# A change to a kernel

A Trainium2 kernel in raw Bass. Each change is traced through the code before it is run; then its result is given, and at the end why.

## The inputs

From the reference program:

~~~python
kernel_name = 'mk_conv_seq_d2_conv_nchw128_4f1c5e'
~~~

The reference program's inputs, by name, type and shape:

~~~text
x: float32 [4, 128, 64, 64]
L0_conv_norm_w: float32 [128]
L0_conv_norm_b: float32 [128]
L0_conv_qkv_w: float32 [384, 128]
L0_conv_qkv_b: float32 [384]
L0_conv_proj_w: float32 [128, 128]
L0_conv_proj_b: float32 [128]
L1_conv_w1: float32 [128, 128, 3, 3]
L1_conv_g1: float32 [128]
L1_conv_b1: float32 [128]
L1_conv_w_off: float32 [18, 128, 3, 3]
L1_conv_b_off: float32 [18]
L1_conv_w2: float32 [128, 128, 3, 3]
L1_conv_g2: float32 [128]
L1_conv_b2: float32 [128]
~~~

## The kernel

This version passes the check below. Parts that the changes do not touch are left out, as marked.

~~~python
import math
import concourse.bass as bass
from concourse import mybir
from contextlib import ExitStack
F32 = mybir.dt.float32
F16 = mybir.dt.float16
I32 = mybir.dt.int32
ALU = mybir.AluOpType
ACT = mybir.ActivationFunctionType
AX = mybir.AxisListType
B, C, HH, WW = 4, 128, 64, 64
N = HH * WW
NG_SIZE = C // 32
EPS = 1e-5
NCH = N // 512
# ... lines 16 to 19 left out
KT = CH // 128
# ... lines 21 to 25 left out
TAPS = 9
NOFF = 2 * TAPS
OPEN = 64
TW = 4
GROUPS = B * N // 128
GPI = N // 128
HALF = 16
NHALF = GROUPS // HALF
WR = TW + 2 + 2 * 2
WC = 12
KW = WR * WC
REACH = 2.0
SY = 2 * 6 + 1
SX = 2 * 5 + 1
PASSES = SY * SX
SLOTS = WW // TW + 2
PITCH = TW * SLOTS
GUARD = 64
IMG_ROWS = HH + 2
ROWS = 448
ZREP = ROWS * PITCH * 2 * C // (128 * 768)
NBUF = 4
# ... lines 48 to 55 left out
W_ALL = W_2 + TAPS * C
H_2 = 3 * C
H_ALL = H_2 + TAPS * C
Q_STEP = {0: 1, 2: 2, 3: 3}
K_ID, K_GRP, K_JR = 0, 128, 256
# ... lines 61 to 76 stand in the diff
    with ctx:
        def sem(name):
            return ctx.enter_context(nc.semaphore(name))
        def sb_in(scope, name, shape, dt):
            return scope.enter_context(nc.sbuf_tensor(name, shape, dt))
        WF = sb_in(ctx, "weights_f32", [128, W_ALL], F32)
        WH = sb_in(ctx, "weights_hi", [128, H_ALL], F16)
        WL = sb_in(ctx, "weights_lo", [128, H_ALL], F16)
# ... lines 85 to 91 stand in the diff
        l0 = ExitStack()
        XIN = sb_in(l0, "x_image", [128, N], F32)
        HNh = sb_in(l0, "h_hi", [128, N], F16)
        HNl = sb_in(l0, "h_lo", [128, N], F16)
        Qh = sb_in(l0, "q_hi", [128, 2, N], F16)
# ... lines 97 to 101 left out
        P = sb_in(l0, "probs", [128, CPT, CH], F32)
# ... lines 103 to 115 left out
        ST6 = sb_in(l0, "gn_stats", [128, NCH, 6], F32)
        l0.close()
        l1 = ExitStack()
        Y = sb_in(l1, "y1_then_z", [128, B, N], F32)
        OFF = sb_in(l1, "offsets", [128, B * 32, NOFF], F32)
# ... lines 121 to 135 stand in the diff
        VH = sb_in(l1e, "conv1_in_hi", [128, 4, HH + 2, WW // 2], F16)
        VL = sb_in(l1e, "conv1_in_lo", [128, 4, HH + 2, WW // 2], F16)
# ... lines 138 to 148 stand in the diff
        SOh = sb_in(l1b, "sampled_hi", [128, 2, TAPS, 128], F16)
        SOl = sb_in(l1b, "sampled_lo", [128, 2, TAPS, 128], F16)
        l1b.close()
        l1c = ExitStack()
# ... lines 153 to 155 left out
        PS = ctx.enter_context(nc.psum_tensor("psum", [128, 8, 512], F32))
        s_w = sem("weights_loaded")
        s_wb = sem("conv_weights_loaded")
        s_wc = sem("conv_weights_split")
        s_xq = [sem(f"first_image_loaded{i}") for i in range(4)]
        s_k = sem("constants_loaded")
        s_kl = sem("late_constants_loaded")
        s_zf = sem("zero_rows_stored")
        s_open = sem("opened")
        s_set = sem("setup_steps")
        s_wh = sem("weights_hi_ready")
        s_ws = sem("weights_ready")
        s_bp = sem("bias_product")
        s_pz = sem("pool_cleared")
        s_x = sem("image_loaded")
        s_tr = [sem(f"probs_dma_transposed{i}") for i in range(CPT)]
        s_xr = [sem(f"residual_loaded{i}") for i in range(2)]
        s_xo = [sem(f"x1_stored{i}") for i in range(2)]
# ... lines 174 to 179 stand in the diff
            gn="gn_steps", gs="gn_stats_ready", gp="gn_product", rs="gn_rstd", h32="h_affine", hh="h_hi_ready", hl="h_lo_ready",
            qkv="qkv_product", evh="qkv_hi_ready", evl="qkv_lo_ready",
            S="scores", mx="chunk_max", nb="exp_bias_ready", exp="chunk_exp", nm="row_max", al="factor_ready", ph="probs_hi_ready", pl="probs_lo_ready",
            T="probs_transposed", hi="probsT_hi_ready", lo="probsT_lo_ready",
            av="values", oc="values_added", rc="sum_inverse_ready", on="attn_rows_ready", ft="attn_transposed", x1="x1_ready",
            wg="conv1_w_steps", vf="conv1_in_ready", chi="conv1_in_hi_ready", clo="conv1_in_lo_ready", cv="conv1", m1="conv1_copied",
            eo="conv1_pair_ready", ye="y1_ready", bs="y1_stats",
            hA="h1_ready", hp="h1_split", of="offset_conv", oe="offset_rows_ready", ot="offset_transposed",
            ocp="offset_copied", xt="h1_transposed", xth="h1T_hi_ready", xe="h1T_ready",
# ... lines 189 to 200 stand in the diff
            return nc.Fori(start, end, engines=[eng.engine], hint_back_edge=True)
        block = ctx.enter_context(nc.Block())
        @block.sync
        def _(sp):
# ... lines 205 to 207 left out
            sp.dma_start(CN[:, :], consts[:, 0:K_LO]).then_inc(s_k, 16)
# ... lines 209 to 238 left out
            with sp.Fori(0, B) as b:
                for rb in range(NCH):
                    after(sp, "vf", b * NCH + (rb - 3))
                    rows = x1_dram[b, :, 512 * rb:512 * rb + 512].rearrange("c (r w) -> c r w", w=WW)
                    sp.dma_start(XC[:, rb % 4, :, 1:WW + 1], rows).then_inc(s_xc[rb % 4], 16)
                    if rb < 7:
# ... lines 245 to 247 left out
                        sp.dma_start(zeros[:, zs, :], ZT[:, None, :].to_broadcast([128, ZREP // 28, 768])).then_inc(s_zf, 16)
            sp.dma_start(CL[:, :], consts[:, K_LO:K_ALL]).then_inc(s_kl, 16)
            sp.wait_ge(s_zf, 16 * 28)
            for b in range(B):
                for rb in range(NCH):
                    after(sp, "xe", b * NCH + (rb + 1))
                    for r in range(TW):
# ... lines 255 to 279 stand in the diff
                sp.dma_start(FX[:, i, :], x1_dram[i // 4, :, 1024 * (i % 4):1024 * (i % 4) + 1024]).then_inc(s_fx[i // 4], 16)
            for i in range(4 * B):
                after(sp, "fa", i + 1)
                sp.dma_start(out[i // 4, :, 1024 * (i % 4):1024 * (i % 4) + 1024], FX[:, i, :]).then_inc(s_fo, 16)
            sp.wait_ge(s_fo, 4 * B * 16)
        @block.gpsimd
        def _(po):
            for k in s:
                po.sem_inc(s[k], OPEN)
            for k in s_xo + s_xs + s_tr:
                po.sem_inc(k, OPEN)
            po.sem_inc(s_open, 1)
# ... lines 292 to 299 left out
            for c in range(NCH):
                xc = XIN[:, 512 * c:512 * c + 512]
                po.tensor_scalar(xc, xc, SM[:, 16:17], SM[:, 18:19], ALU.mult, ALU.add).then_inc(s["h32"], 1)
            po.wait_ge(s_wb, 16)
            woff = WF[:, W_OFF:W_1].rearrange("p (k o) -> p k o", k=TAPS)
            po.tensor_scalar(OW[:, 0, :, 0:NOFF], woff, 1.0, None, ALU.mult).then_inc(s_wc, 1)
            po.tensor_scalar(WH[:, H_2:H_ALL], WF[:, W_2:W_ALL], 1.0, None, ALU.mult).then_inc(s_wc, 1)
# ... lines 307 to 348 left out
            po.memset(XC[:, :, :, WW + 1:WW + 2], 0.0).then_inc(s_pz, 1)
            for t in (VH, VL):
                po.memset(t[:, :, 0, :], 0.0)
                po.memset(t[:, :, HH + 1, :], 0.0).then_inc(s_pz, 1)
            po.memset(ZT[:, :], 0.0).then_inc(s_pz, 1)
            po.wait_ge(s_pz, 5)
            def conv1_in(b, rb):
# ... lines 356 to 362 left out
                po.tensor_tensor(VF[:, rb % 4, 3, :, :], ends[1][:, 1], ends[1][:, 0], ALU.subtract).then_inc(s["vf"], 1)
# ... lines 364 to 366 left out
            for t in (PDh, PDl):
                po.memset(t[:, 0, :], 0.0)
                po.memset(t[:, HH + 1, :], 0.0)
                po.memset(t[:, 1:HH + 1, 0:1], 0.0)
# ... lines 371 to 381 stand in the diff
                    po.tensor_tensor(HX[:, hb, :, :, :],
                                     CN[:, K_JR:K_JC].rearrange("p (k j) -> p k j", k=TAPS)[:, None, :, :].to_broadcast([128, HALF, TAPS, WR]),
                                     OFF[:, bass.ds(q0, HALF), 0:TAPS][:, :, :, None].to_broadcast([128, HALF, TAPS, WR]),
                                     ALU.subtract).then_inc(s["hd"], 1)
                else:
                    po.tensor_tensor(HY[:, hb, :, :, :],
                                     CN[:, K_JC:K_LO].rearrange("p (k j) -> p k j", k=TAPS)[:, None, :, :].to_broadcast([128, HALF, TAPS, WC]),
                                     OFF[:, bass.ds(q0, HALF), TAPS:NOFF][:, :, :, None].to_broadcast([128, HALF, TAPS, WC]),
                                     ALU.subtract).then_inc(s["hd"], 1)
            def interp(q, hb, g):
                after(po, "tt", q * 3 - 3)
                for a in range(WC // TW):
                    last = po.tensor_tensor(SS[:, g % 2, :, WR * TW * a:WR * TW * a + WR * TW].rearrange("p k (j x) -> p k j x", j=WR),
# ... lines 395 to 415 stand in the diff
        def _(act):
            act.wait_ge(s_open, 1)
            act.wait_ge(s_set, 2)
            act.activation(WH[:, 0:H_2], WF[:, 0:H_2], ACT.Copy).then_inc(s_wh, 1)
            def unit(b, t, par, j, scores, late2, late4, final, phase):
                U = b * CPI + t * CPT + j
                T_ = b * QT + t
                if final and j == 0:
                    after(act, "rc", T_ - 1)
                    after(act, "ft", T_ - 2)
                    act.activation(ON[:, :], ACC[:, par, 0:128], ACT.Copy, scale=RC[:, par, :]).then_inc(s["on"], 1)
# ... lines 427 to 430 left out
                if late2:
# ... lines 432 to 434 left out
                    act.activation(PTh[k][:, :, :].rearrange("p m q -> p (m q)"), PS[:, 4 + j % 2, 0:CH - 128 * DT[k]],
                                   ACT.Copy).then_inc(s["hi"], 1)
                if scores:
# ... lines 438 to 441 left out
                    act.activation(P[:, j, :], sc, ACT.Exp, bias=NB[:, par, j:j + 1]).then_inc(s["exp"], 1)
# ... lines 443 to 454 left out
            def qkv_hi(b, c, kind, bank):
# ... lines 456 to 459 left out
                else:
                    dst = (Qh, Kh)[kind][:, b % 2, 512 * c:512 * c + 512]
                    bias = SM[:, 2:3] if kind == 0 else vec(V_BK)
# ... lines 463 to 479 left out
            def conv1_copy(m, rb):
                after(act, "cv", m + 1)
                after(act, "eo", 2 * m - 2)
                act.activation(S1[:, rb % 2, :], PS[:, 2 * (rb % 4) + 1, 0:256], ACT.Copy).then_inc(s["m1"], 1)
# ... lines 484 to 495 left out
            def h1_staged(m, par):
                after(act, "xt", m + 1)
                act.wait_ge(s_xs[par], (m - par) * 32 + OPEN)
                src = PS[:, 4 + par, :].rearrange("p (t c) -> p t c", c=C)
                act.activation(XS[:, par, :, 0:C], src, ACT.Copy).then_inc(s["xth"], 1)
            def offset_rows(m, par):
                after(act, "of", m + 1)
                after(act, "ot", m - 1)
                for y in range(2):
                    band = slice(256 * y, 256 * y + 256)
                    dst = OE[:, par, band].rearrange("p (t r x) -> p t r x", r=TW, x=TW)
                    src = PS[:, par, band].rearrange("p (r t x) -> p t r x", r=TW, x=TW)
                    last = act.activation(dst, src, ACT.Identity, bias=vec(V_BO))
                last.then_inc(s["oe"], 1)
            def offset_pixels(m, par):
# ... lines 511 to 517 stand in the diff
                        after(act, "hp", n - 3)
                        after(act, "xt", n - 3)
                        ys = Y[:, bass.ds(b, 1), 512 * rb:512 * rb + 512].rearrange("p a n -> p (a n)")
                        act.activation(HT[:, rb % 4, :], ys, ACT.Relu, scale=SM[:, 13:14], bias=SM[:, 15:16]).then_inc(s["hA"], 1)
                    if rb < NCH + 2 and (rb >= 2 or not first):
                        h1_staged(n - 2, rb % 2)
                    if rb < NCH + 3 and (rb >= 3 or not first):
# ... lines 525 to 538 stand in the diff
                    after(act, "mm", q * 3 - 3)
                src = PS[0:KW, i, 0:384].rearrange("p (k t x) -> p k t x", k=3, t=8)
                dst = STh[0:KW, g % 2, :, 3 * i:3 * i + 3, :].rearrange("p t k x -> p k t x")
                act.activation(dst, src, ACT.Copy).then_inc(s["th"], 1)
            def sampled(q, g, i):
                t0, nt = SECT[i]
                after(act, "mm", q * 3 + (i + 1))
                if i == 0:
                    after(act, "c2", q - 1)
# ... lines 548 to 578 stand in the diff
                    half_image(u * 2 + 2, 0, False, False)
# ... lines 580 to 585 stand in the diff
                act.activation(FX[:, i, :], FX[:, i, :], ACT.Relu, bias=SM[:, 25:26]).then_inc(s["fa"], 1)
        @block.vector
        def _(ve):
            step = [0]
            def link(ins):
                step[0] += 1
                ins.then_inc(s_set, 1)
                ve.wait_ge(s_set, step[0])
# ... lines 594 to 602 left out
            ve.tensor_tensor(SM[:, 3:4], PS[:, 7, 0:1], vec(V_BP), ALU.add).then_inc(s_ws, 1)
            ve.wait_ge(s_ws, 1)
            def unit(b, t, par, j, scores, late2, late4, final, phase):
                U = b * CPI + t * CPT + j
                T_ = b * QT + t
                if scores:
                    after(ve, "S", U + 1)
                    sc = PS[:, 2 * (j % 2):2 * (j % 2) + 2, :].rearrange("p a n -> p (a n)")
                    ve.tensor_reduce(NM[:, par, j:j + 1], sc, AX.X, ALU.max, negate=True).then_inc(s["mx"], 1)
# ... lines 612 to 628 left out
            def values_add(b, U, T_, par, j):
                after(ve, "av", U + 1)
                acc = ACC[:, par, 0:129]
                src = PS[:, 6 + j % 2, 0:129]
# ... lines 633 to 649 left out
            def gn_stats(b, c):
                if c % 2 == 0:
                    ve.wait_ge(s_xq[c // 2], 16)
                ins = ve.bn_stats(ST6[:, c, :], XIN[:, 512 * c:512 * c + 512])
# ... lines 654 to 764 left out
            lstep = [0]
            def l1(ins):
                lstep[0] += 1
                ins.then_inc(s["l1"], 1)
                after(ve, "l1", lstep[0])
# ... lines 770 to 773 left out
                after(ve, "l1p", sem_n)
# ... lines 775 to 782 left out
            def offset_finish(b, step):
                f0 = b * FIN
                od = OFF[:, bass.ds(b * GPI, GPI), :]
                if step == 0:
                    after(ve, "ocp", b * NCH + NCH)
                    ins = ve.tensor_tensor(od, od, low, ALU.max)
                elif step == 1:
                    after(ve, "fin", f0 + 1)
                    ins = ve.tensor_tensor(od, od, HIGH[:, :, :], ALU.min)
                else:
                    after(ve, "fin", f0 + 2)
                    ins = ve.tensor_reduce(SM[:, bass.ds(b + 48, 1)], od, AX.XY, ALU.max, apply_absolute_value=True)
                ins.then_inc(s["fin"], 1)
            def h1_split(b, rbs, first):
                for rb in rbs:
                    n = b * NCH + rb
                    if rb < NCH:
# ... lines 800 to 805 left out
                        ve.tensor_tensor(PDl[w], ht, PDh[w], ALU.subtract).then_inc(s["hp"], 1)
                    if rb >= 2 or not first:
                        after(ve, "xth", n - 1)
                        src = PS[:, 4 + rb % 2, :].rearrange("p (t c) -> p t c", c=C)
                        xs = XS[:, rb % 2, :, :]
                        ve.tensor_tensor(xs[:, :, C:2 * C], src, xs[:, :, 0:C], ALU.subtract).then_inc(s["xe"], 1)
# ... lines 812 to 815 left out
                h1_split(b, range(NCH), False)
            h1_split(B - 1, range(NCH, NCH + 2), False)
            for step in range(FIN):
                offset_finish(B - 1, step)
# ... lines 820 to 832 stand in the diff
                src = PS[0:KW, i, 0:384].rearrange("p (k t x) -> p k t x", k=3, t=8)
                hi = STh[0:KW, g % 2, :, 3 * i:3 * i + 3, :].rearrange("p t k x -> p k t x")
                lo = STl[0:KW, g % 2, :, 3 * i:3 * i + 3, :].rearrange("p t k x -> p k t x")
                ve.tensor_tensor(lo, src, hi, ALU.subtract).then_inc(s["tl"], 1)
            def sampled_lo(q, g, i):
                t0, nt = SECT[i]
                after(ve, "xh", q * 3 + (i + 1))
                src = PS[:, 3 + i, 0:144 * nt].rearrange("p (t k x) -> p t k x", t=nt, k=TAPS)
                hi = SOh[:, g % 2, :, 16 * t0:16 * (t0 + nt)].rearrange("p k (t x) -> p t k x", x=16)
                lo = SOl[:, g % 2, :, 16 * t0:16 * (t0 + nt)].rearrange("p k (t x) -> p t k x", x=16)
                ve.tensor_tensor(lo, src, hi, ALU.subtract).then_inc(s["xl"], 1)
            def z_add(q, h, g):
                after(ve, "c2", q + 1)
                band = yflat[:, bass.ds(h * (HALF * 128) + (g // 2) * 256, 256)].rearrange("p (r s t x) -> p s t r x", r=TW, s=2, t=8)
# ... lines 847 to 853 stand in the diff
                    ve.bn_stats(bs, yflat[:, bass.ds(h * (HALF * 128) + c * 512, 512)]).then_inc(s["bs"], 1)
                def half_image(h, gs, first):
                    q0 = n * GROUPS + h * HALF
                    for g in gs:
                        if g < HALF:
                            for i in range(3):
                                interp_lo(q0 + g, g, i)
                        if 3 <= g < HALF + 3:
                            z_add(q0 + (g - 3), h, g - 3)
                        elif g < 3 and not first:
                            z_add(q0 + (g - 3), h - 1, g - 3 + HALF)
                        if g <= HALF and (g or not first):
                            for i in range(3):
                                sampled_lo(q0 + (g - 1), (g + 1) % 2, i)
                        if g >= 4 and g % 4 == 3:
                            z_stats(h, g // 4 - 1)
                        elif g == 3 and not first:
                            z_stats(h - 1, 3)
# ... lines 872 to 878 stand in the diff
            assert lstep[0] == L1_AB2
            for i in range(4 * B):
                ve.wait_ge(s_fx[i // 4], 64)
                ve.scalar_tensor_tensor(FX[:, i, :], Y[:, i // 4, 1024 * (i % 4):1024 * (i % 4) + 1024], SM[:, 23:24],
                                        FX[:, i, :], ALU.mult, ALU.add).then_inc(s["fr"], 1)
        @block.tensor
        def _(pe):
# ... lines 886 to 891 left out
            pe.matmul(PS[:, 7, 0:1], WF[:, W_PROJ:W_PROJ + C], vec(V_BV), start=True, stop=True).then_inc(s_bp, 1)
            pe.matmul(PS[:, 6, 0:C], WF[:, 2 * C:3 * C], WF[:, W_PROJ:W_PROJ + C], start=True, stop=True).then_inc(s_bp, 1)
            pe.wait_ge(s_ws, 1)
            pe.wait_ge(s_k, 16)
            def scores_of(b, U, t, j):
# ... lines 897 to 899 left out
                for e in range(2):
                    ks = slice(CH * j + 512 * e, CH * j + 512 * e + 512)
                    last = three(PS[:, 2 * (j % 2) + e, :], Qh[:, p, qs], Ql[:, p, qs], Kh[:, p, ks], Kl[:, p, ks], True, True)
                last.then_inc(s["S"], 1)
            def transposes(U, j, bank):
                after(pe, "exp", U + 1)
                after(pe, "lo", U - 1)
                for m in range(DT[j], KT):
                    at = 128 * (m - DT[j])
                    last = pe.transpose(PS[:, bank, at:at + 128], P[:, j, 128 * m:128 * m + 128], ident)
                last.then_inc(s["T"], 1)
            def values(p, U, T_, j):
                after(pe, "lo", U + 1)
                after(pe, "oc", U - 1)
                for n in range(KT):
# ... lines 915 to 919 left out
                    dst = PS[:, 6 + j % 2, 0:129]
                    pe.matmul(dst, th, Vh[:, p, v, 0:129], start=n == 0, stop=False)
                    pe.matmul(dst[:, 0:128], th, Vl[:, p, v, :], start=False, stop=False)
                    last = pe.matmul(dst, tl, Vh[:, p, v, 0:129], start=False, stop=n == KT - 1)
# ... lines 924 to 961 left out
            def qkv(b, c, kind, bank):
# ... lines 963 to 965 left out
                if kind < 2:
                    w = slice(kind * C, kind * C + C)
                    last = three(PS[:, bank, :], WH[:, w], WL[:, w], HNh[:, cs], HNl[:, cs], True, True)
                else:
                    w = slice(2 * C, 3 * C)
                    for i in range(4):
                        m = slice(512 * c + 128 * i, 512 * c + 128 * i + 128)
                        last = three(PS[:, bank, 128 * i:128 * i + 128], HNh[:, m], HNl[:, m], WH[:, w], WL[:, w], True, True)
# ... lines 974 to 988 left out
            with repeat(pe, 0, B) as b:
                for rb in range(NCH):
                    after(pe, "clo", b * NCH + min(rb + 2, NCH))
                    after(pe, "ye", b * NCH + (rb - 3))
                    for v in (2, 3, 0, 1):
                        dst = PS[:, 2 * (rb % 4) + v // 2, 256 * (v % 2):256 * (v % 2) + 256]
                        for dx in range(3):
# ... lines 996 to 998 left out
                            last = three(dst, wh, wl, vh, vl, dx == 0, dx == 2)
# ... lines 1000 to 1005 left out
            def offset_image(b, rbs, first):
                for rb in rbs:
                    n = b * NCH + rb
                    if rb < NCH:
                        after(pe, "hA", n + 1)
                        after(pe, "xe", n - 1)
                        for r in range(TW):
                            src = HT[:, rb % 4, :].rearrange("p (i r) -> p r i", r=TW)[:, r, :]
                            last = pe.transpose(PS[:, 4 + rb % 2, 128 * r:128 * r + 128], src, ident)
                        last.then_inc(s["xt"], 1)
                        after(pe, "hp", b * NCH + min(rb + 2, NCH))
                        after(pe, "oe", n - 1)
                        for i in range(3 * TAPS):
                            k, term = divmod(i, 3)
                            dx, dy = divmod(k, 3)
                            win = (slice(None), slice(8 * rb + dx, 8 * rb + dx + 8), slice(dy, dy + WW))
                            g = 32 * (i % 4)
                            dst = PS[g:g + 32, rb % 2, :].rearrange("p (r w) -> p r w", w=WW)
                            last = pe.matmul(dst, OW[:, int(term == 1), k, :], (PDh, PDh, PDl)[term][win], start=i < 4,
                                             stop=i >= 3 * TAPS - 4, tile_position=(0, g))
                        last.then_inc(s["of"], 1)
                    if rb >= 2 or not first:
                        after(pe, "oe", n - 1)
                        after(pe, "ocp", n - 3)
                        for t in range(4):
                            tt = slice(128 * t, 128 * t + 128)
                            last = pe.matmul(PS[:, 2 + rb % 2, NOFF * t:NOFF * t + NOFF], OE[:, rb % 2, tt], CL[:, K_SEL - K_LO:K_ALL - K_LO], start=True, stop=True)
                        last.then_inc(s["ot"], 1)
            offset_image(0, range(NCH), True)
# ... lines 1035 to 1045 stand in the diff
                    after(pe, "tl", q * 3 + (i - 2))
                    for k in range(3):
                        last = pe.transpose(PS[0:KW, i, 128 * k:128 * k + 128], SS[:, g % 2, 3 * i + k, :], ident)
                    last.then_inc(s["tt"], 1)
            def sample(q, g, i):
# ... lines 1051 to 1054 left out
                for t in range(t0, t0 + nt):
                    xw = XW[0:KW, (g // 2) % NBUF, 8 * (g % 2) + t, :]
                    sh = STh[0:KW, g % 2, t, :, :].rearrange("p k x -> p (k x)")
                    sl = STl[0:KW, g % 2, t, :, :].rearrange("p k x -> p (k x)")
                    last = three(PS[:, 3 + i, 144 * (t - t0):144 * (t - t0) + 144], xw[:, 0:C], xw[:, C:2 * C], sh, sl, True, True)
                last.then_inc(s["mm"], 1)
            def conv2(q, g, dx):
                if dx == 0:
                    after(pe, "xl", q * 3 + 3)
                    after(pe, "z", q - 1)
                for k in range(3 * dx, 3 * dx + 3):
                    w = slice(H_2 + k * C, H_2 + k * C + C)
# ... lines 1067 to 1073 stand in the diff
                        q = hid * HALF + g
                        if g < HALF:
                            interp_transposes(q, g)
                        for i in range(3):
                            if g <= HALF and (g or not first):
                                p = (g - 1) % HALF
                                if i == 0 and p % 2 == 0:
                                    pe.wait_ge(s_ld[(p // 2) % NBUF], (hid * 2 + ((g - 1) // 8 + 1)) * 48)
                                sample(q - 1, p, i)
                            if g >= 2 or not first:
                                conv2(q - 2, g % 2, i)
                half_image(0, range(HALF), True)
# ... lines 1086 to 1091 stand in the diff
        return b * (3 * NCH) + 3 * c + kind
    return FIRST.index((c, kind)) if (c, kind) in FIRST else len(FIRST) + c - 1
def schedule(eng, unit, extra):
    def tile(b, t, par, phase):
        for j in range(CPT):
            first, past = b == 0 and phase == 0, phase is None
# ... lines 1098 to 1124 left out
def kernel(**inputs):
# ... lines 1126 to 1137 left out
    consts = np.zeros((128, K_ALL), np.float32)
# ... lines 1139 to 1143 left out
    jc = np.arange(WC)[None, None, :] - c[:, None, None] - dy[None, :, None] - 3
    consts[:, K_JR:K_JC] = jr.reshape(128, -1)
    consts[:, K_JC:K_LO] = jc.reshape(128, -1)
    q = np.arange(GPI)[None, :, None]
# ... lines 1148 to 1158 stand in the diff
    out = nc.dram_tensor("out", (B, C, HH, WW), F32, kind="ExternalOutput").ap()
    build(nc, aps["x"], aps["weights"], aps["consts"], out)
    r = run(nc, [arrays], core_ids=[0])
    return r.results[0]["out"]
~~~

## The check

Each version is built for the chip and then run in the instruction-level simulator with its race detector on. The run must end, and the outputs must be finite and agree with the reference within bounds. A version can fail by a data race, a semaphore race, a deadlock, NaN or inf, wrong values, a read of memory that it has not written, or a refusal by the build. The simulator fills memory that was never written with NaN and refuses most reads of bytes that still belong to an earlier tile.

## Change 1, to the kernel above

~~~diff
--- before.py
+++ after.py
@@ -61,16 +61,18 @@
 K_JC = K_JR + TAPS * WR
 K_LO = K_JC + TAPS * WC
 K_SH = K_LO + GPI * NOFF
-K_CA = K_SH + 2 * (PASSES + PASSES // 2)
-K_CB = K_CA + 6
-K_SEL = K_CB + 6
+K_CA = K_SH + 2 * (PASSES + 1)
+K_CB = K_CA + 3
+K_SEL = K_CB + 3
 K_ALL = K_SEL + NOFF
 GN_STEPS = 9
-L1_VAR1, L1_AB1, L1_MAX, L1_FLAG, L1_VAR2, L1_AB2 = 2, 5, 6, 9, 11, 14
+L1_VAR1, L1_AB1, L1_MAX, L1_VAR2, L1_AB2 = 2, 5, 6, 8, 11
+FLAG = 3
 FIN = 3
 def build(nc, x, weights, consts, out):
     x1_dram = nc.dram_tensor("x1_scratch", [B, C, N], F32, kind="Internal").ap()
     xt_dram = nc.dram_tensor("xt_scratch", [ROWS * PITCH, 2 * C], F16, kind="Internal").ap()
+    max_dram = nc.dram_tensor("largest_scratch", [128, 1], F32, kind="Internal").ap()
     out = out.rearrange("b c h w -> b c (h w)")
     x = x.rearrange("b c h w -> b c (h w)")
     ctx = ExitStack()
@@ -85,7 +87,7 @@
         CN = sb_in(ctx, "constants", [128, K_LO], F32)
         OW = sb_in(ctx, "offset_w", [128, 2, TAPS, 32], F16)
         SM = sb_in(ctx, "small", [128, 64], F32)
-        CNT = sb_in(ctx, "pass_counts", [1, 6], I32)
+        CNT = sb_in(ctx, "pass_counts", [1, 3], I32)
         WGh = sb_in(ctx, "conv1_w_hi", [128, 4, 3, C], F16)
         WGl = sb_in(ctx, "conv1_w_lo", [128, 4, 3, C], F16)
         ident = CN[:, K_ID:K_ID + 128]
@@ -121,15 +123,11 @@
         BS = sb_in(l1, "bn_stats", [128, B * NCH, 6], F32)
         CL = sb_in(l1, "late_constants", [128, K_ALL - K_LO], F32)
         XS = sb_in(l1, "xt_stage", [128, 2, 4, 2 * C], F16)
+        ZT = sb_in(l1, "zeros_f16", [128, 768], F16)
+        FLR = sb_in(l1, "largest_row", [1, 128], F32)
         l1a = ExitStack()
-        ZT = sb_in(l1a, "zeros_f16", [128, 768], F16)
-        HIGH = sb_in(l1a, "offset_high", [128, GPI, NOFF], F32)
         PDh = sb_in(l1a, "padded_hi", [128, HH + 2, WW + 2], F16)
         PDl = sb_in(l1a, "padded_lo", [128, HH + 2, WW + 2], F16)
-        l1d = ExitStack()
-        HT = sb_in(l1d, "h1_rows", [128, 4, 512], F32)
-        OE = sb_in(l1d, "offset_rows", [128, 2, 512], F32)
-        l1d.close()
         l1e = ExitStack()
         XC = sb_in(l1e, "x1_rows", [128, 4, 8, WW + 2], F32)
         VF = sb_in(l1e, "conv1_in", [128, 4, 4, 8, WW // 2], F32)
@@ -138,11 +136,16 @@
         S1 = sb_in(l1e, "conv1_copy", [128, 2, 256], F32)
         EO = sb_in(l1e, "conv1_pair", [128, 2, 2, 256], F32)
         l1e.close()
+        l1d = ExitStack()
+        HT = sb_in(l1d, "h1_rows", [128, 4, 512], F32)
+        OE = sb_in(l1d, "offset_rows", [128, 2, 512], F32)
+        HIGH = sb_in(l1d, "offset_high", [128, GPI, NOFF], F32)
+        XW = sb_in(l1d, "xt_windows", [128, NBUF, WW // TW, 2 * C], F16)
+        HX = sb_in(l1d, "row_hats", [128, 2, HALF, TAPS, WR], F32)
+        HY = sb_in(l1d, "col_hats", [128, 2, HALF, TAPS, WC], F32)
+        l1d.close()
         l1a.close()
         l1b = ExitStack()
-        XW = sb_in(l1b, "xt_windows", [128, NBUF, WW // TW, 2 * C], F16)
-        HX = sb_in(l1b, "row_hats", [128, 2, HALF, TAPS, WR], F32)
-        HY = sb_in(l1b, "col_hats", [128, 2, HALF, TAPS, WC], F32)
         SS = sb_in(l1b, "interp", [128, 2, TAPS, KW], F32)
         STh = sb_in(l1b, "interpT_hi", [128, 2, 8, TAPS, 16], F16)
         STl = sb_in(l1b, "interpT_lo", [128, 2, 8, TAPS, 16], F16)
@@ -174,6 +177,9 @@
         s_xc = [sem(f"rows_loaded{i}") for i in range(4)]
         s_xs = [sem(f"xt_stored{i}") for i in range(2)]
         s_ld = [sem(f"windows_loaded{i}") for i in range(NBUF)]
+        s_fs = sem("largest_stored")
+        s_go = sem("count_read")
+        s_fl = sem("largest_row_loaded")
         s_fx = [sem(f"final_loaded{i}") for i in range(B)]
         s_fo = sem("final_stored")
         names = dict(
@@ -189,12 +195,17 @@
             hd="distances", hb="distances_abs", hx="hats_ready", pr="interp_ready", fin="offset_steps", sh="pass_shift",
             tt="interp_transposed", th="interpT_hi_ready", tl="interpT_lo_ready", mm="sampled",
             xh="sampled_hi_ready", xl="sampled_lo_ready", c2="conv2", z="z_added", dsh="shift_steps",
-            l1="bn_steps", l1p="bn_rstd", fl="flag_product", fz="z_cleared", fr="final_sum", fa="final_relu")
+            l1="bn_steps", l1p="bn_rstd", fg="flag_steps", fz="z_cleared", fr="final_sum", fa="final_relu")
         s = {k: sem(v) for k, v in names.items()}
         def after(eng, key, count):
             eng.wait_ge(s[key], count + OPEN)
         def stored(eng, slot_sem, n):
             eng.wait_ge(slot_sem, n * 16 + OPEN)
+        def count_passes(eng, n, regs):
+            after(eng, "fg", n * FLAG + FLAG)
+            eng.sem_inc(s_go, 1)
+            for r, (col, most) in regs:
+                eng.reg_mov(r, eng.value_load(CNT[0:1, col:col + 1], min_val=1, max_val=most))
         def vec(i):
             return WF[:, i:i + 1]
         def repeat(eng, start, end):
@@ -255,25 +266,42 @@
                         slot = (b * IMG_ROWS + (GUARD + 8 * rb)) * PITCH + (1 + r * SLOTS)
                         dst = bass.AP(xt_dram.tensor, slot * (2 * C), [[PITCH * 2 * C, 8], [2 * C, WW // TW], [1, 2 * C]])
                         sp.dma_start(dst, XS[:, rb % 2, r, :]).then_inc(s_xs[rb % 2], 16)
-            for i in range(2):
-                stored(sp, s_xs[i], B * NCH * 2)
-            after(sp, "l1", L1_FLAG)
-            ny = sp.value_load(CNT[0:1, 2:3], min_val=1, max_val=SY)
-            nx = sp.value_load(CNT[0:1, 3:4], min_val=1, max_val=SX)
-            sy0 = sp.value_load(CNT[0:1, 4:5], min_val=0, max_val=SY // 2)
-            sx0 = sp.value_load(CNT[0:1, 5:6], min_val=0, max_val=SX // 2)
+            ry, rx = sp.alloc_register("passes_y"), sp.alloc_register("passes_x")
+            sp.reg_mov(ry, 1)
+            sp.reg_mov(rx, 1)
+            with sp.Fori(0, ry) as iy_:
+                iy = sp.snap(iy_, min_val=0, max_val=SY - 1)
+                with sp.Fori(0, rx) as ix_:
+                    ix = sp.snap(ix_, min_val=0, max_val=SX - 1)
+                    sy = sp.snap((iy + SY // 2) % SY, min_val=0, max_val=SY - 1)
+                    sx = sp.snap((ix + SX // 2) % SX, min_val=0, max_val=SX - 1)
+                    def windows(b, i):
+                        after(sp, "mm", (iy * SX + ix) * (3 * GROUPS) + b * (3 * GPI) + 6 * (i - (NBUF - 1)))
+                        row = sy * WR + b * IMG_ROWS + (GUARD + TW * i - 3 - WR * (SY // 2))
+                        slot = row * PITCH + sx * (WC // TW) + (0 - (WC // TW) * (SX // 2))
+                        for a in range(WC // TW):
+                            src = bass.AP(xt_dram.tensor, (slot + a) * (2 * C),
+                                          [[PITCH * 2 * C, WR], [SLOTS * 2 * C, TW], [1, WW // TW * 2 * C]])
+                            sp.dma_start(XW[WR * TW * a:WR * TW * a + WR * TW, i % NBUF, :, :], src).then_inc(s_ld[i % NBUF], 16)
+                    def image_windows(b, last):
+                        for i in range(2):
+                            stored(sp, s_xs[i], b * (NCH * 2) + NCH * 2)
+                            sp.sem_inc(s_go, 1)
+                        for i in range(HH // TW):
+                            if i == HH // TW - 1 and not last:
+                                stored(sp, s_xs[0], b * (NCH * 2) + (NCH * 2 + TW))
+                                sp.sem_inc(s_go, 1)
+                            windows(b, i)
+                    with sp.Fori(0, B - 1) as b:
+                        image_windows(b, False)
+                    n = iy * SX + ix
+                    after(sp, "l1", L1_MAX)
+                    sp.dma_start(max_dram, SM[:, 28:29]).then_inc(s_fs, 16)
+                    sp.wait_ge(s_fs, n * 16 + 16)
+                    sp.dma_start(FLR[:, :], max_dram.rearrange("p a -> a p")).then_inc(s_fl, 16)
+                    image_windows(B - 1, True)
+                    count_passes(sp, n, ((ry, (1, SY)), (rx, (2, SX))))
             npass = sp.value_load(CNT[0:1, 0:1], min_val=1, max_val=PASSES)
-            with sp.Fori(0, ny) as iy:
-                with sp.Fori(0, nx) as ix:
-                    with sp.Fori(0, B) as b:
-                        for i in range(HH // TW):
-                            after(sp, "mm", (iy * SX + ix) * (3 * GROUPS) + b * (3 * GPI) + 6 * (i - (NBUF - 1)))
-                            row = (iy + sy0) * WR + b * IMG_ROWS + (GUARD + TW * i - 3 - WR * (SY // 2))
-                            slot = row * PITCH + (ix + sx0) * (WC // TW) + (0 - (WC // TW) * (SX // 2))
-                            for a in range(WC // TW):
-                                src = bass.AP(xt_dram.tensor, (slot + a) * (2 * C),
-                                              [[PITCH * 2 * C, WR], [SLOTS * 2 * C, TW], [1, WW // TW * 2 * C]])
-                                sp.dma_start(XW[WR * TW * a:WR * TW * a + WR * TW, i % NBUF, :, :], src).then_inc(s_ld[i % NBUF], 16)
             for i in range(4 * B):
                 if i == 0:
                     after(sp, "z", npass * GROUPS)
@@ -371,11 +399,26 @@
                 po.memset(t[:, 1:HH + 1, WW + 1:WW + 2], 0.0).then_inc(s_pz, 1)
             after(po, "l1", L1_VAR1)
             po.tensor_tensor(SM[:, 12:13], SM[:, 11:12], SM[:, 0:1], ALU.pow).then_inc(s["l1p"], 1)
+            def first_distances(k):
+                if k == 0:
+                    after(po, "fin", 2)
+                    after(po, "cv", B * NCH)
+                gs = slice(4 * (k % 4), 4 * (k % 4) + 4)
+                if k < 4:
+                    j = CN[:, K_JR:K_JC].rearrange("p (k j) -> p k j", k=TAPS)[:, None, :, :].to_broadcast([128, 4, TAPS, WR])
+                    d = OFF[:, gs, 0:TAPS][:, :, :, None].to_broadcast([128, 4, TAPS, WR])
+                    ins = po.tensor_tensor(HX[:, 0, gs, :, :], j, d, ALU.subtract)
+                else:
+                    j = CN[:, K_JC:K_LO].rearrange("p (k j) -> p k j", k=TAPS)[:, None, :, :].to_broadcast([128, 4, TAPS, WC])
+                    d = OFF[:, gs, TAPS:NOFF][:, :, :, None].to_broadcast([128, 4, TAPS, WC])
+                    ins = po.tensor_tensor(HY[:, 0, gs, :, :], j, d, ALU.subtract)
+                if k % 4 == 3:
+                    ins.then_inc(s["hd"], 1)
             for m in range(B * NCH):
                 after(po, "hA", m + 1)
                 po.memset(Y[:, m // NCH, 512 * (m % NCH):512 * (m % NCH) + 512], 0.0).then_inc(s["fz"], 1)
-            after(po, "l1", L1_FLAG)
-            npass = po.value_load(CNT[0:1, 0:1], min_val=1, max_val=PASSES)
+                if m in range(2 * NCH, 3 * NCH):
+                    first_distances(m - 2 * NCH)
             def distances(hid, q0, hb, which):
                 if which == 0:
                     after(po, "pr", hid * HALF - HALF)
@@ -395,21 +438,27 @@
                                             HX[:, hb, g, :, :, None].to_broadcast([128, TAPS, WR, TW]),
                                             HY[:, hb, g, :, None, TW * a:TW * a + TW].to_broadcast([128, TAPS, WR, TW]), ALU.mult)
                 last.then_inc(s["pr"], 1)
-            with po.Fori(0, npass) as n:
-                def half_image(h, hb, last):
+            after(po, "of", B * NCH)
+            after(po, "ot", B * NCH)
+            after(po, "xt", B * NCH)
+            passes = po.alloc_register("passes")
+            po.reg_mov(passes, 1)
+            with po.Fori(0, passes) as n:
+                def half_image(h, hb, image):
                     hid = n * NHALF + h
                     after(po, "hx", hid * 2 + 2)
                     for g in range(HALF):
                         interp(hid * HALF + g, hb, g)
-                        if not last and g in (5, 8):
-                            distances(hid + 1, (h + 1) * HALF, 1 - hb, int(g == 8))
-                for w in range(2):
-                    distances(n * NHALF, 0, 0, w)
+                        if g == 5 and image is not None:
+                            after(po, "fin", image * FIN + 2)
+                        if g in (5, 8):
+                            distances(hid + 1, (h + 1) * HALF if image is not None else 0, 1 - hb, int(g == 8))
                 with repeat(po, 0, NHALF // 2 - 1) as u:
-                    half_image(u * 2, 0, False)
-                    half_image(u * 2 + 1, 1, False)
-                half_image(NHALF - 2, 0, False)
-                half_image(NHALF - 1, 1, True)
+                    half_image(u * 2, 0, u)
+                    half_image(u * 2 + 1, 1, u + 1)
+                half_image(NHALF - 2, 0, B - 1)
+                half_image(NHALF - 1, 1, None)
+                count_passes(po, n, ((passes, (0, PASSES)),))
             after(po, "l1", L1_VAR2)
             po.tensor_tensor(SM[:, 22:23], SM[:, 21:22], SM[:, 0:1], ALU.pow).then_inc(s["l1p"], 1)
         @block.scalar
@@ -511,7 +560,21 @@
                 after(act, "ot", m + 1)
                 src = PS[:, 2 + par, 0:4 * NOFF].rearrange("p (t k) -> p t k", t=4)
                 act.activation(OFF[:, bass.ds(m * 4, 4), :], src, ACT.Copy).then_inc(s["ocp"], 1)
-            def offset_image(b, rbs, first):
+            def hats(hid, hb, step):
+                shift = SM[:, 32 + step % 2:33 + step % 2]
+                dst = (HX, HY)[step % 2][:, hb, :, :, :]
+                if step < 2:
+                    after(act, "hd", hid * 2 + (step + 1))
+                    act.activation(dst, dst, ACT.Abs, bias=shift).then_inc(s["hb"], 1)
+                else:
+                    after(act, "hb", hid * 2 + (step - 1))
+                    act.activation(dst, dst, ACT.Relu, scale=-1.0, bias=1.0).then_inc(s["hx"], 1)
+            def shift_of(n):
+                act.activation(SM[:, 32:34], CL[:, bass.ds(n * 2 + (K_SH - K_LO), 2)], ACT.Copy).then_inc(s["sh"], 1)
+                after(act, "sh", n + 1)
+            act.wait_ge(s_kl, 16)
+            shift_of(0)
+            def offset_image(b, rbs, first, hoist=False):
                 for rb in rbs:
                     n = b * NCH + rb
                     if rb < NCH:
@@ -525,14 +588,13 @@
                         offset_rows(n - 3, (rb + 1) % 2)
                     if rb >= 4 or not first:
                         offset_pixels(n - 4, rb % 2)
+                    if hoist and rb in (1, 3, 5, 7):
+                        hats(0, 0, rb // 2)
             offset_image(0, range(NCH), True)
-            with repeat(act, 1, B) as b:
+            with repeat(act, 1, B - 1) as b:
                 offset_image(b, range(NCH), False)
+            offset_image(B - 1, range(NCH), False, True)
             offset_image(B - 1, range(NCH, NCH + 4), False)
-            after(act, "l1", L1_FLAG)
-            after(act, "xe", B * NCH)
-            npass = act.value_load(CNT[0:1, 0:1], min_val=1, max_val=PASSES)
-            first_pass = act.value_load(CNT[0:1, 1:2], min_val=0, max_val=PASSES // 2)
             def interp_hi(q, g, i):
                 after(act, "tt", q * 3 + (i + 1))
                 if i == 0:
@@ -548,31 +610,23 @@
                 src = PS[:, 3 + i, 0:144 * nt].rearrange("p (t k x) -> p t k x", t=nt, k=TAPS)
                 dst = SOh[:, g % 2, :, 16 * t0:16 * (t0 + nt)].rearrange("p k (t x) -> p t k x", x=16)
                 act.activation(dst, src, ACT.Copy).then_inc(s["xh"], 1)
-            with act.Fori(0, npass) as n:
-                def hats(hid, hb, step):
-                    shift = SM[:, 32 + step % 2:33 + step % 2]
-                    dst = (HX, HY)[step % 2][:, hb, :, :, :]
-                    if step < 2:
-                        after(act, "hd", hid * 2 + (step + 1))
-                        act.activation(dst, dst, ACT.Abs, bias=shift).then_inc(s["hb"], 1)
-                    else:
-                        after(act, "hb", hid * 2 + (step - 1))
-                        act.activation(dst, dst, ACT.Relu, scale=-1.0, bias=1.0).then_inc(s["hx"], 1)
+            passes = act.alloc_register("passes")
+            act.reg_mov(passes, 1)
+            with act.Fori(0, passes) as n_:
+                n = act.snap(n_, min_val=0, max_val=PASSES - 1)
                 def half_image(h, hb, first, last):
                     hid = n * NHALF + h
                     for g in range(HALF):
                         q = hid * HALF + g
                         for i in range(3):
                             interp_hi(q, g, i)
-                        if not last and g in (10, 11, 12, 13):
+                        if last and g == 9:
+                            shift_of(n + 1)
+                        if g in (10, 11, 12, 13):
                             hats(hid + 1, 1 - hb, g - 10)
                         if g or not first:
                             for i in range(3):
                                 sampled(q - 1, (g + 1) % 2, i)
-                act.activation(SM[:, 32:34], CL[:, bass.ds((n + first_pass) * 2 + (K_SH - K_LO), 2)], ACT.Copy).then_inc(s["sh"], 1)
-                after(act, "sh", n + 1)
-                for step in range(4):
-                    hats(n * NHALF, 0, step)
                 half_image(0, 0, True, False)
                 with repeat(act, 0, NHALF // 2 - 1) as u:
                     half_image(u * 2 + 1, 1, False, False)
@@ -580,6 +634,7 @@
                 half_image(NHALF - 1, 1, False, True)
                 for i in range(3):
                     sampled(n * GROUPS + (GROUPS - 1), 1, i)
+                count_passes(act, n, ((passes, (0, PASSES)),))
             after(act, "l1", L1_AB2)
             for i in range(4 * B):
                 after(act, "fr", i + 1)
@@ -820,13 +875,9 @@
             after(ve, "fin", B * FIN)
             l1(ve.tensor_reduce(SM[:, 28:29], SM[:, 48:48 + B], AX.X, ALU.max))
             assert lstep[0] == L1_MAX
-            after(ve, "fl", 1)
-            l1(ve.tensor_reduce(SM[0:1, 29:30], PS[0:1, 6, 0:128], AX.X, ALU.max))
-            l1(ve.tensor_scalar(SM[0:1, 30:31], SM[0:1, 29:30], REACH, None, ALU.is_gt))
-            l1(ve.scalar_tensor_tensor(CNT[0:1, :], CL[0:1, K_CA - K_LO:K_CB - K_LO], SM[0:1, 30:31], CL[0:1, K_CB - K_LO:K_SEL - K_LO], ALU.mult, ALU.add))
-            assert lstep[0] == L1_FLAG
             after(ve, "fz", B * NCH)
-            npass = ve.value_load(CNT[0:1, 0:1], min_val=1, max_val=PASSES)
+            passes = ve.alloc_register("passes")
+            ve.reg_mov(passes, 1)
             yflat = Y[:, :, :].rearrange("p b n -> p (b n)")
             def interp_lo(q, g, i):
                 after(ve, "th", q * 3 + (i + 1))
@@ -847,7 +898,18 @@
                 yz = band[:, g % 2, :, :, :]
                 src = PS[:, 6 + g % 2, 0:128].rearrange("p (t r x) -> p t r x", t=8, r=TW)
                 ve.tensor_tensor(yz, src, yz, ALU.add).then_inc(s["z"], 1)
-            with ve.Fori(0, npass) as n:
+            with ve.Fori(0, passes) as n:
+                def flag(step):
+                    if step == 0:
+                        ve.wait_ge(s_fl, n * 16 + 16)
+                        ins = ve.tensor_reduce(SM[0:1, 29:30], FLR[:, :], AX.X, ALU.max)
+                    elif step == 1:
+                        ins = ve.tensor_scalar(SM[0:1, 30:31], SM[0:1, 29:30], REACH, None, ALU.is_gt)
+                    else:
+                        ins = ve.scalar_tensor_tensor(CNT[0:1, :], CL[0:1, K_CA - K_LO:K_CB - K_LO], SM[0:1, 30:31],
+                                                      CL[0:1, K_CB - K_LO:K_SEL - K_LO], ALU.mult, ALU.add)
+                    ins.then_inc(s["fg"], 1)
+                    after(ve, "fg", n * FLAG + (step + 1))
                 def z_stats(h, c):
                     after(ve, "z", n * GROUPS + h * HALF + (4 * c + 4))
                     bs = BS[:, bass.ds(h * 4 + c, 1), :].rearrange("p a n -> p (a n)")
@@ -872,7 +934,11 @@
                 half_image(0, range(HALF), True)
                 with repeat(ve, 1, NHALF) as h:
                     half_image(h, range(HALF), False)
+                for step in range(FLAG):
+                    flag(step)
                 half_image(NHALF - 1, range(HALF, HALF + 4), False)
+                count_passes(ve, n, ((passes, (0, PASSES)),))
+            npass = ve.value_load(CNT[0:1, 0:1], min_val=1, max_val=PASSES)
             after(ve, "bs", (npass + 1) * (B * NCH))
             ve.tensor_copy(SM[:, 41:42], BS[:, B * NCH - 1, 1:2])
             norm(L1_VAR2, 20, vec(V_G2), vec(V_B2), 2)
@@ -1035,11 +1101,6 @@
             with repeat(pe, 1, B) as b:
                 offset_image(b, range(NCH), False)
             offset_image(B - 1, range(NCH, NCH + 2), False)
-            after(pe, "l1", L1_MAX)
-            pe.transpose(PS[0:1, 6, 0:128], SM[:, 28:29], ident).then_inc(s["fl"], 1)
-            after(pe, "l1", L1_FLAG)
-            after(pe, "xe", B * NCH)
-            npass = pe.value_load(CNT[0:1, 0:1], min_val=1, max_val=PASSES)
             def interp_transposes(q, g):
                 after(pe, "pr", q + 1)
                 for i in range(3):
@@ -1067,7 +1128,11 @@
                     last = three(PS[:, 6 + g % 2, 0:128], WH[:, w], WL[:, w], SOh[:, g % 2, k, :], SOl[:, g % 2, k, :], k == 0, k == TAPS - 1)
                 if dx == 2:
                     last.then_inc(s["c2"], 1)
-            with pe.Fori(0, npass) as n:
+            after(pe, "xe", B * NCH)
+            after(pe, "ocp", B * NCH)
+            passes = pe.alloc_register("passes")
+            pe.reg_mov(passes, 1)
+            with pe.Fori(0, passes) as n:
                 def half_image(h, gs, first):
                     hid = n * NHALF + h
                     for g in gs:
@@ -1086,6 +1151,7 @@
                 with repeat(pe, 1, NHALF) as h:
                     half_image(h, range(HALF), False)
                 half_image(NHALF - 1, range(HALF, HALF + 2), False)
+                count_passes(pe, n, ((passes, (0, PASSES)),))
 FIRST = [(0, 1), (0, 2), (0, 0)] + [(c, kind) for c in range(1, NCH) for kind in (1, 2)] + [(NCH - 1, 0)]
 def order(b, c, kind):
     if b:
@@ -1148,11 +1214,11 @@
     row = TW * (q // 2) + r[:, None, None] + dx[None, None, :] - 1
     col = 32 * (q % 2) + (TW * t + c)[:, None, None] + dy[None, None, :] - 1
     consts[:, K_LO:K_SH] = -1.0 - np.concatenate([row, col], axis=2).reshape(128, -1)
-    shifts = [(WR * (i - SY // 2), WC * (j - SX // 2)) for i in range(SY) for j in range(SX)]
+    shifts = [(WR * ((i + SY // 2) % SY - SY // 2), WC * ((j + SX // 2) % SX - SX // 2)) for i in range(SY) for j in range(SX)]
     consts[:, K_SH:K_SH + 2 * PASSES] = np.array(shifts).reshape(1, -1)
-    consts[:, K_CA:K_CB] = (PASSES - 1, -(PASSES // 2), SY - 1, SX - 1, -(SY // 2), -(SX // 2))
+    consts[:, K_CA:K_CB] = (PASSES - 1, SY - 1, SX - 1)
     consts[:, K_SEL:K_ALL] = p[:, None] % 32 == np.arange(NOFF)[None, :]
-    consts[:, K_CB:K_SEL] = (1, PASSES // 2, 1, 1, SY // 2, SX // 2)
+    consts[:, K_CB:K_SEL] = (1, 1, 1)
     arrays = {"x": np.ascontiguousarray(a["x"]), "weights": np.ascontiguousarray(weights), "consts": consts}
     nc = bacc.Bacc("TRN2", target_bir_lowering=False, num_devices=1)
     aps = {k: nc.dram_tensor(k, v.shape, F32, kind="ExternalInput").ap() for k, v in arrays.items()}
~~~

### Trace

1. Hunks in order.
 - Constants: `K_SH` holds PASSES+1 shift pairs, `K_CA`/`K_CB` hold 3 each; `L1_*` is renumbered, `FLAG = 3` is new, and so is `max_dram`.
 - `CNT` becomes [1,3]. ZT moves to l1, `FLR` is new there. l1e is opened before l1d; HIGH, XW, HX and HY join l1d.
 - Semaphores `s_fs`, `s_go`, `s_fl`, `fg`; `fl` goes. `count_passes` is new.
 - SP: loops bounded by registers, waits per image, the maximum goes through DRAM.
 - Pool: `first_distances`, `fin` waits, next-pass distances.
 - ACT: hoisted hats, `shift_of(n + 1)`.
 - VE: the flag is computed inside the pass. PE: the flag transpose goes.
 - Host: shift order is rotated.

2. Layout, in approximate bytes from the l1a base. PDh+PDl = 2·66·66·2 = 17424. l1e: XC 17424–25872, VF –42256, VH –59152, VL –76048, S1 –78096, EO –82192. l1d: HT 17424–25616, OE –29712, HIGH –32016, XW –64784, HX –76304, HY –90128. l1b: SS 8640, STh/STl/SOh/SOl 4608 each, end 27072. Does l1b run over tiles that live with it? It covers PD, HT and part of OE, and ends below HIGH, so XW, HX and HY are clear.

3. Space. The old l1a peak was 1536+2304+17424+64768 = 86032; now 90128, with ZT and FLR (2048) in l1 and CL 584 smaller. The growth is about 5.5 KiB. Printed l1 tiles: Y 65536, OFF 9216, BS 768, CL 3552, XS 4096, ZT+FLR 2048 = 85216, plus 90128 = 175344. The persistent tiles are roughly 27 KiB (part of the weight widths is left out). About 203 kB against about 208 KiB leaves several KiB.

4. Does SS/STh overwrite PD, HT or OE while they are read? SS is written after Pool's `after(po, "of", B * NCH)`, `"ot"`, `"xt"`. `of` completes after `hp` (the VE read of HT), `xt` covers PE's HT read, `ot` covers OE. ACT and VE reach STh/STl only through `pr`, then `tt`. Those three lines replace the removed flag waits.

5. Do HX/HY written early hit conv1 tiles? HX[:,0] is 64784–70544 (VL), HY[:,0] is 76304–83216 (S1, EO). `first_distances` waits `fin` 2 and `cv` B·NCH = 32. All conv1 matmuls are then done, and VE's conv1 reads precede `offset_finish(0, 1)`. OFF of image 0 is clamped by then. k=3 and k=7 each raise `hd`, so 2 in all, as `hats(0, 0, ·)` expects.

6. Can that wait lock up? k=0 follows `hA` 17 (m=16); `fin` 2 needs image 0's `ocp` and VE, neither of which needs Pool's memsets. ACT's first hoisted hat is in image 3, rb=1; it needs `hd` 1, given at m=19, i.e. `hA` 20, already issued. No cycle.

7. HIGH now lies in VF. Its write is in left-out lines; the printed reads are in `offset_finish`, after conv1. No verdict is drawn from the unseen line.

8. XW over VF/VH/VL: the first load follows `stored(sp, s_xs[i], 16)` for image 0, whose XS chunks come from h1, hence after the conv1 statistics.

9. xt_dram halo: i=15 reads rows 57..66 (10 rows from 4·15−3), row 66 being the next image's row 0. The line `stored(sp, s_xs[0], b * 16 + 20)` covers that image's chunk 0, four DMAs on parity 0. i=14 ends at row 62; i=0 reaches back to finished rows. Can another increment meet those waits? `h1_staged` waits `(m - par) * 32 + OPEN` before XS is rewritten, so the chunk after next is stored only when this one's 64 has landed. The thresholds are unambiguous, which matters because the Trainium skill on DMA warns that two DMAs in flight on one semaphore can satisfy a wait early.

10. Shifts. `(0+6)%13-6 = 0` and `(0+5)%11-5 = 0` on the host; SP has sy=6, sx=5, giving row offset −3 and slot offset 0. For i=12 the host gives (18%13)−6 = −1 and SP gives sy=5: equal. `shift_of(143)` reads columns 862–863, still below K_CA at 864, and zero-filled.

11. Hats counts: `sh` is 1 from `shift_of(0)`; pass n waits n+2 after its own increment. Hid 0 gives `hb`/`hx` 2, Pool waits `hid*2+2` = 2. A middle one, hid 5: distances raise `hd` to 14 for hid 6, ACT waits 13 and 14. Pool's image arguments: half 2u leads to half 2u+1 (image u), half 2u+1 to 2u+2 (image u+1); 6 to 7 is image 3. They match. In the last half the extra distances are waited for by ACT's `hd` waits.

12. FX (its declaration is left out; 16 tiles of 4 KiB by its uses) may cover XW and the first bytes of HX. The late hats at g=10..13 precede ACT's later `sampled`, and the Trainium skill on PSUM calls the ScalarE queue strict FIFO. `xh`, `xl`, `c2`, `z` then lead to SP's `after(sp, "z", npass * GROUPS)`. This closes by the last `xh`.

13. PSUM: PE enters after `xe` and `ocp` 32. Banks 0/1 were read under `oe` before `ot`, 2/3 under `ocp`, 4/5 under `xe`. Banks 6/7 lose only the flag product. No two engines meet on a bank.

14. Flag. SP stores SM col 28 after `l1` 6, waits `s_fs` 16, loads FLR on `s_fl`. VE waits 16, reduces, compares, writes CNT, each step followed by an `fg` wait. Is SP stuck behind VE? The load is issued before image 3's windows, and VE needs it only after half 7's g=15. VE enters the pass after L1_MAX, whose inputs come from the finished offset phase. Images 0–2 therefore advance and SP reaches the load. All engines wait `fg` 3 for pass 0; VE raised it itself. `L1_VAR2` = 8 and `L1_AB2` = 11 equal the old numbers less the three steps removed.

15. CNT or FLR rewritten in the next pass while read? VE's pass n+1 flag depends on data from ACT, PE and Pool after their loads, and on SP's next `s_fl`. FLR's reload follows `fg`. `s_go` is never waited on in a printed line.

16. The bounds `ry`, `rx` and `passes` are rewritten in the loop body. With the small-offset case CNT gives 1 and the loop ends after one trip whether or not the bound is reread. For 143 trips the bound must be reread at the back edge; whether the builder does this is not stated, nor is anything about `%` in snap. This is open but not a fault by the printed lines.

17. Weighing. No line printed gives a fault. The riskiest new access is Pool's write of HX/HY over conv1 tiles, closed by `after(po, "cv", B * NCH)` with `fin` 2; next are the xt_dram reads, closed by the extra TW wait. Residual risk lies in HIGH's unseen write and the register bounds. The forecast is that it passes.

Verdict before the run: it passes the check (chance of passing: 74 in 100).

### Result

The version passed the check. It also gave the right result on a Trainium2 chip.

## Why change 1 passed

A near version failed with a data race:

~~~text
PsumBankConflict: PSUM bank conflict (core 0): PE WRITE(psum) and the earlier Activation READ(psum) both use PSUM bank 2, partitions 0-31, and nothing orders them: the earlier instruction is Activation instruction #2149 and engine PE is only synchronized with Activation instructions through #2148.
Prior Instruction I-10415 : ACT Activation wait:S[offset_transposed]>=95 out=[dt.float32@offsets_set+2160:[[2304, 128], [1, 72]]] in=[dt.float32@psum_set+1024:[[4096, 128], [1, 72]], 0, 1, 0] func=ActivationFunctionType.Copy  update:S[offset_copied]++1
[cut]
~~~

From that version to this one:

~~~diff
--- before.py
+++ after.py
@@ -1130,4 +1130,5 @@
                     last.then_inc(s["c2"], 1)
             after(pe, "xe", B * NCH)
+            after(pe, "ocp", B * NCH)
             passes = pe.alloc_register("passes")
             pe.reg_mov(passes, 1)
~~~

The place where the near version broke is PE's entry to the pass loop. The removed `after(pe, "l1", L1_MAX)` had indirectly held PE back until all of ACT's offset copies were done: `L1_MAX` follows `fin`, and `offset_finish` waits for the image's last `ocp`.

Without it, PE's last `ocp` wait is `after(pe, "ocp", n - 3)` at n = 33, so 30 copies, m = 0 to 29. The copies with m = 30 and 31 read banks 2 and 3 and may still be pending. `after(pe, "xe", B * NCH)` does not cover them, and the `pr` path leads back to hats that ACT issues before the m = 30 copy.

`after(pe, "ocp", B * NCH)`, 32, closes this. It is the only line by which the near version differs. There the message names Activation #2149, waiting `offset_transposed` >= 95 = 64 + 31, so m = 30, reading bank 2, while PE is synchronized only through #2148. The PE write is the i = 2 transpose in `interp_transposes`, `PS[0:KW, i, ...]`, the only printed PE write to bank 2 in the pass loop; the part of the message shown prints no PE instruction.

The rule is in the message and in the Trainium skill on PSUM: two engines on the same bank and quadrant must be ordered. The near version on a chip: not run.

The trace in hindsight. The forecast was right. Step 13 decided it: "2/3 under `ocp`" is the protection whose absence the near version's message shows, though the step named no PE writer for those banks and did not work out that the older wait stops at 30. Step 7 (the write of HIGH) and part of step 3 (the weight widths) rested on left-out lines; the pass settles that the build found room and that no race was reported there. Step 16's doubt about `%` in `snap` is settled as far as the build goes. Whether a loop bound rewritten in the body is reread for 143 trips stays open: the printed results do not show that the large-offset path ran.

To carry over. When a change removes a wait that stood before an engine's next phase, list each PSUM bank that phase writes and the last reader the removed wait covered indirectly; here the waits that remained, on `xe` and on `ocp` at n - 3, left the last two offset copies uncovered until a direct `ocp` wait was added.
